# A change to a kernel

A Trainium2 kernel in Tile. Each change is traced through the code before it is run; then its result is given, and at the end why.

## The inputs

From the reference program:

~~~python
kernel_name = 'mk_perceiver_d1_seqx_r2_412ca3'
~~~

The reference program's inputs, by name, type and shape:

~~~text
x: float32 [16, 64, 512]
ctx_1024: float32 [16, 512, 512]
mask_BxS2_bf1: bool [16, 512]
L0_xattn_g_x: float32 [512]
L0_xattn_b_x: float32 [512]
L0_xattn_g_l: float32 [512]
L0_xattn_b_l: float32 [512]
L0_xattn_w_q: float32 [512, 512]
L0_xattn_w_kv: float32 [512, 1024]
L0_xattn_w_out: float32 [512, 512]
L0_xattn_g_o: float32 [512]
L0_xattn_b_o: float32 [512]
L0_attn_Wq: float32 [512, 512]
L0_attn_Wk: float32 [512, 512]
L0_attn_Wv: float32 [512, 512]
L0_attn_Wo: float32 [512, 512]
L0_attn_lambda_q1: float32 [32]
L0_attn_lambda_k1: float32 [32]
L0_attn_lambda_q2: float32 [32]
L0_attn_lambda_k2: float32 [32]
L0_attn_ln_w: float32 [64]
L0_attn_ln_b: float32 [64]
L0_ffn_w_gate: float32 [1408, 512]
L0_ffn_w_up: float32 [1408, 512]
L0_ffn_w_down: float32 [512, 1408]
~~~

## The kernel

This version passes the check below. Parts that the changes do not touch are left out, as marked.

~~~python
# ... lines 1 to 5 stand in the diff
from concourse.masks import make_identity
from concourse._compat import with_exitstack
F32 = mybir.dt.float32
F32R = mybir.dt.float32r
U32 = mybir.dt.uint32
U8 = mybir.dt.uint8
AF = mybir.ActivationFunctionType
ALU = mybir.AluOpType
AX = mybir.AxisListType
PSUM = bass.MemoryType.PSUM
DRAM = bass.MemoryType.DRAM
P = 128
D = 512
KC = D // P
B = 16
S = 64
N = 512
NJ = N // P
NT = B * S // P
FF = 1408
NF = FF // P
BLK = 16
CHUNKS = [(at, min(D, FF - at)) for at in range(0, FF, D)]
MASKED = 3.0e38
BIG = 3.4e38
# ... lines 31 to 36 stand in the diff
def f32(t):
    return t.bitcast(F32)
class Common:
    def __init__(self, ctx, tc):
        nc = tc.nc
        self.tc, self.nc = tc, nc
        const = ctx.enter_context(tc.tile_pool(name="const", bufs=1))
        self.const = const
        self.ident = const.tile([P, P], F32, tag="ident", name="ident")
        make_identity(nc, self.ident)
        self.mhalf = const.tile([P, 8], F32, tag="mhalf", name="mhalf")
# ... lines 48 to 53 stand in the diff
        self.slots = ctx.enter_context(tc.tile_pool(name="slots", bufs=1))
        self.ps_mm = ctx.enter_context(tc.tile_pool(name="ps_mm", bufs=3, space=PSUM))
        self.ps_tr = ctx.enter_context(tc.tile_pool(name="ps_tr", bufs=2, space=PSUM))
        self.ps_sim = ctx.enter_context(tc.tile_pool(name="ps_sim", bufs=1, space=PSUM))
        self.ps_av = ctx.enter_context(tc.tile_pool(name="ps_av", bufs=1, space=PSUM))
    def slot(self, n, name, dt=F32R, shape=(P, KC, D)):
        return self.slots.tile(list(shape), dt, tag=f"s{n}", name=name)
    def mm(self, name):
        return self.ps_mm.tile([P, D], F32, tag="mm", name=name)
    def tr(self, name):
        return self.ps_tr.tile([P, D], F32, tag="tr", name=name)
    def product(self, ps, parts, ks, start=True, stop=True):
        terms = [(0, 2), (0, 3), (1, 2)]
        n, last = 0, len(terms) * len(ks) - 1
        for i, j in terms:
            for k in ks:
                p = parts(k)
                self.nc.tensor.matmul(
                    ps, lhsT=p[i], rhs=p[j], start=start and n == 0, stop=stop and n == last
                )
                n += 1
    def split(self, hi, lo, src, by=None):
        self.nc.scalar.copy(hi, src)
        (by or self.nc.vector).tensor_tensor(lo, src, f32(hi), ALU.subtract)
    def halves(self, raw, hi, lo, src, by=None):
        self.nc.sync.dma_start(raw, src.rearrange("(k p) n -> p k n", p=P))
        for k in range(KC):
            self.split(hi[:, k, :], lo[:, k, :], raw[:, k, :], by)
        return hi, lo
    def rstd(self, var, n, eps, scale, name):
        nc = self.nc
        r = self.small.tile([P, n], F32, tag=f"rstd{n}", name=f"rstd_{name}")
        nc.gpsimd.tensor_scalar(r, var, scale, eps, ALU.mult, ALU.add)
        nc.gpsimd.tensor_tensor(r, r, self.mhalf[:, :n], ALU.pow)
        return r
    def moments(self, src, name, out=None):
        nc = self.nc
        st = self.small.tile([P, 6], F32, tag="st", name=f"st_{name}")
        mv = out if out is not None else self.small.tile([P, 2], F32, tag="mv", name=f"mv_{name}")
        nc.vector.bn_stats(st, src)
        nc.vector.bn_aggr(mv, st)
        r = mv[:, 1:2]
        nc.gpsimd.tensor_scalar(r, r, 1.0, LN_EPS, ALU.mult, ALU.add)
        self.last = nc.gpsimd.tensor_tensor(r, r, self.mhalf[:, :1], ALU.pow).ins
# ... lines 98 to 112 stand in the diff
        def spread(t):
            return t.unsqueeze(2).to_broadcast([P, nb, BLK])
        m = self.small.tile([P, nb], F32, tag="q_m", name=f"qm_{name}")
        s = self.small.tile([P, nb], F32, tag="q_s", name=f"qs_{name}")
        e = pool.tile([P, n], F32, tag=tag, name=f"qe_{name}")
        nc.vector.tensor_reduce(m, blocks(w), AX.X, ALU.max, apply_absolute_value=True)
# ... lines 119 to 132 stand in the diff
    def __init__(self, ctx, tc):
        pool = ctx.enter_context(tc.tile_pool(name="scratch", bufs=1, space=DRAM))
        def dram(name, shape):
            return pool.tile(shape, F32, tag=name, name=name)
        self.q = [dram(f"q_d{g}", [P, GB, KC, 2, S]) for g in range(B // GB)]
        self.k = [dram(f"k_d{g}", [P, GB, KC, 2, S]) for g in range(B // GB)]
        self.v = [dram(f"v_d{p}", [P, D]) for p in range(NT)]
        self.mr = [dram(f"mr_d{b}", [1, 2 * N]) for b in range(B)]
        self.gu = {
            (w, c): dram(f"{w}_d{c}", [P, 2, KC, n])
            for w in ("g", "u")
            for c, (_, n) in enumerate(CHUNKS)
        }
        self.dn = [dram(f"d_d{c}", [P, 2, n // P, D]) for c, (_, n) in enumerate(CHUNKS)]
class Quantise:
    def __init__(self, cm, sc, w1, w2, i):
        self.cm, self.sc, self.w1, self.w2 = cm, sc, w1, w2
        self.jobs = [(w, i["w_gate" if w == "g" else "w_up"], n, None) for n in range(NF) for w in "gu"]
        self.jobs += [("d", i["w_down"], r, c) for c in range(len(CHUNKS)) for r in range(KC)]
        self.jobs.reverse()
        self.ready = []
    def quantise(self, count=1):
        for _ in range(min(count, len(self.jobs))):
            job = which, src, r, c = self.jobs.pop()
# ... lines 157 to 163 stand in the diff
        for _ in range(min(count, len(self.ready))):
            (which, _, r, c), w = self.ready.pop(0)
            nk = KC if c is None else CHUNKS[c][1] // P
            pt = cm.tr(f"qt_{which}_{r}_{c}")
            cm.transpose_chunks(pt, w, nk)
            hl = self.w1.tile([P, 2, KC, P], F32R, tag="q_hl", name=f"qhl_{which}_{r}_{c}")[:, :, :nk, :]
            cm.split(hl[:, 0], hl[:, 1], pt[:, : nk * P].rearrange("p (k n) -> p k n", n=P))
            if which == "d":
                dst = self.sc.dn[c][:, :, :, r * P : (r + 1) * P]
            else:
                cc, off = divmod(r, KC)
                dst = self.sc.gu[which, cc][:, :, :, off * P : (off + 1) * P]
            for h in range(2):
                nc.gpsimd.dma_start(dst[:, h], f32(hl[:, h]))
class Context:
    def __init__(self, cm, sc, i, gx, bx):
        self.cm, self.sc, self.i, self.gx, self.bx = cm, sc, i, gx, bx
        self.nat, self.mv, self.raw, self.mr, self.done = {}, {}, {}, {}, {}
    def load(self, b):
        if b < B:
            self.nat[b] = self.cm.slot(11, f"nat_{b}", F32)
            self.cm.nc.sync.dma_start(self.nat[b], self.i["ctx"][b].rearrange("(p j) d -> p j d", j=NJ))
            self.mv[b] = self.cm.small.tile([P, NJ, 2], F32, tag="cmv", name=f"cmv_{b}")
    def stats(self, b, j):
        if b < B:
            nc = self.cm.nc
            st = self.cm.small.tile([P, 6], F32, tag="st", name=f"cst_{b}_{j}")
            nc.vector.bn_stats(st, self.nat[b][:, j, :])
            nc.vector.bn_aggr(self.mv[b][:, j, :], st)
    def spread(self, b):
        if b >= B:
            return
        cm, nc, mv = self.cm, self.cm.nc, self.mv.pop(b)
        self.nat.pop(b)
        self.raw[b] = cm.slot(10, f"raw_{b}", F32)
        nc.sync.dma_start(self.raw[b], self.i["ctxT"][b].rearrange("(c p) n -> p c n", p=P))
        st = cm.small.tile([P, 2, NJ], F32, tag="mrs", name=f"mrs_{b}")
        nc.gpsimd.tensor_scalar(st[:, 1, :], mv[:, :, 1], 1.0, LN_EPS, ALU.mult, ALU.add)
        nc.gpsimd.tensor_tensor(st[:, 1, :], st[:, 1, :], cm.mhalf[:, :NJ], ALU.pow)
        nc.gpsimd.tensor_copy(st[:, 0, :], mv[:, :, 0])
        with nc.allow_non_contiguous_dma(reason="a few words for each partition"):
            nc.gpsimd.dma_start(self.sc.mr[b].rearrange("o (s p j) -> p (o s) j", s=2, j=NJ), st)
        self.mr[b] = cm.slots.tile([P, 2, N], F32, tag="mr", name=f"mr_{b}")
        nc.sync.dma_start(
            self.mr[b].rearrange("p s t -> p (s t)"), self.sc.mr[b].to_broadcast([P, 2 * N])
        )
    def chunk(self, b, c):
        if b >= B:
            return
        cm, nc = self.cm, self.cm.nc
        if c == 0:
            at = 6 + 2 * (b % 2)
            self.done[b] = cm.slot(at, f"xh_{b}"), cm.slot(at + 1, f"xl_{b}")
        hi, lo = (t[:, c, :] for t in self.done[b])
        t, mr = self.raw[b][:, c, :], self.mr[b]
        g, o = self.gx[:, c : c + 1], self.bx[:, c : c + 1]
        nc.gpsimd.tensor_tensor(t, t, mr[:, 0, :], ALU.subtract)
        nc.vector.scalar_tensor_tensor(t, t, g, mr[:, 1, :], ALU.mult, ALU.mult)
        nc.scalar.activation(hi, t, AF.Identity, bias=o)
        nc.vector.scalar_tensor_tensor(lo, t, o, f32(hi), ALU.add, ALU.subtract)
        if c == KC - 1:
            self.raw.pop(b), self.mr.pop(b)
class CrossWeights:
    def __init__(self, cm, i):
        self.cm, self.i = cm, i
# ... lines 229 to 231 left out
    def load(self, *names):
        nc = self.cm.nc
        with nc.allow_non_contiguous_dma(reason="a vector onto partitions"):
            for name in names:
                t = getattr(self, name.replace("_", ""))
                nc.sync.dma_start(t, self.i[name].rearrange("(c p) -> p c", p=P))
class SelfConstants:
    def __init__(self, cm, i):
        self.cm, self.i = cm, i
        nc, const = cm.nc, cm.const
        self.cos = const.tile([P, HEAD_DIM], F32, tag="cos", name="cos")
        self.sin = const.tile([P, HEAD_DIM], F32, tag="sin", name="sin")
        self.neglam = const.tile([P, 1], F32, tag="neglam", name="neglam")
        self.lnwb = const.tile([P, 2], F32, tag="lnwb", name="lnwb")
    def load(self):
        cm, nc, i = self.cm, self.cm.nc, self.i
        nc.sync.dma_start(self.cos, i["cos"])
        nc.sync.dma_start(self.sin, i["sin"])
        lv = cm.const.tile([P, 4, HEAD_DIM], F32, tag="lv", name="lv")
        for n, name in enumerate(("lq1", "lq2", "lk1", "lk2")):
            nc.sync.dma_start(lv[:, n, :], i[name].partition_broadcast(P))
        nc.vector.tensor_tensor(lv[:, :2, :], lv[:, :2, :], lv[:, 2:, :], ALU.mult)
        dots = cm.const.tile([P, 2], F32, tag="dots", name="dots")
        nc.vector.tensor_reduce(dots, lv[:, :2, :], AX.X, ALU.add)
        nc.scalar.activation(dots, dots, AF.Exp)
        nc.vector.tensor_tensor(self.neglam, dots[:, 1:2], dots[:, 0:1], ALU.subtract)
        nc.vector.tensor_scalar(self.neglam, self.neglam, -LAMBDA_INIT, None, ALU.add)
        with nc.allow_non_contiguous_dma(reason="a vector onto partitions"):
            for n, name in enumerate(("ln_w", "ln_b")):
                for h in range(2):
                    nc.sync.dma_start(
                        self.lnwb[h * S : (h + 1) * S, n : n + 1],
                        i[name].rearrange("(p o) -> p o", o=1),
                    )
        nc.vector.tensor_scalar_mul(self.lnwb, self.lnwb, 1.0 - LAMBDA_INIT)
def latents(tc, cm, sc, i, cw, cx, sa):
    with ExitStack() as ctx:
        _latents(ctx, tc, cm, sc, i, cw, cx, sa)
def _latents(ctx, tc, cm, sc, i, cw, cx, sa):
    nc = tc.nc
    pool = ctx.enter_context(tc.tile_pool(name="l_1", bufs=1, reuse_waits="tile"))
    for p in range(GT):
        nc.sync.dma_start(cm.x[p], i["x"][p * P : (p + 1) * P, :])
    def weight(name, hi, lo, src, by=None):
        for k in range(KC):
            raw = pool.tile([P, D], F32, tag="raw", bufs=6, name=f"raw_{name}_{k}")
            nc.sync.dma_start(raw, src[k * P : (k + 1) * P, :])
            cm.split(hi[:, k, :], lo[:, k, :], raw, by)
        return hi, lo
    wq_h = pool.tile([P, KC, D], F32R, tag="wqh", name="wqh")
    wq_l = pool.tile([P, KC, D], F32R, tag="wql", name="wql")
    w_k = cw.w_k = cm.slot(0, "wkh"), cm.slot(1, "wkl")
# ... lines 284 to 294 stand in the diff
            lns[g] = tuple(
                pool.tile([P, KC, GT * P], F32R, tag=f"ln{h}", bufs=2, name=f"ln{h}_{g}") for h in "hl"
            )
        pt = cm.tr(f"lt_{p}")
        cm.transpose_chunks(pt, zs.pop(p), KC)
# ... lines 300 to 309 stand in the diff
    def by_latent(ps):
        return ps.rearrange("p (b q) -> p b q", q=S)
    def queries(g):
        hi, lo = lns[g]
        st = pool.tile([P, GB, KC, 2, S], F32R, tag="qst", bufs=2, name=f"qst_{g}")
        for m in range(KC):
            cols = slice(m * P, (m + 1) * P)
            ps = cm.mm(f"lq_{g}_{m}")[:, : GT * P]
            cm.product(
                ps, lambda k: (wq_h[:, k, cols], wq_l[:, k, cols], hi[:, k, :], lo[:, k, :]), range(KC)
            )
            src = by_latent(ps)
            nc.scalar.mul(st[:, :, m, 0, :], src, S**-0.5)
            nc.vector.scalar_tensor_tensor(
                st[:, :, m, 1, :], src, S**-0.5, f32(st[:, :, m, 0, :]), ALU.mult, ALU.subtract
            )
        nc.gpsimd.dma_start(sc.q[g], f32(st))
    def keys(g):
        hi, lo = lns[g]
        st = pool.tile([P, GB, KC, 2, S], F32R, tag="kst", bufs=1, name=f"kst_{g}")
        for m in range(KC):
            cols = slice(m * P, (m + 1) * P)
            ps = cm.mm(f"lk_{g}_{m}")[:, : GT * P]
            cm.product(
                ps,
# ... lines 335 to 337 left out
            cm.split(st[:, :, m, 0, :], st[:, :, m, 1, :], by_latent(ps))
        nc.gpsimd.dma_start(sc.k[g], f32(st))
    def values(g):
        hi, lo = lns[g]
        for n in range(GT):
            p = g * GT + n
            rows = slice(n * P, (n + 1) * P)
            ps = cm.mm(f"lv_{p}")
            cm.product(
                ps,
                lambda k: (hi[:, k, rows], lo[:, k, rows], w_v[0][:, k, :], w_v[1][:, k, :]),
                range(KC),
            )
# ... lines 351 to 361 stand in the diff
    for g in range(last + 1):
        nxt = range((g + 1) * GT, min((g + 2) * GT, NT))
        for p in nxt:
            nc.sync.dma_start(cm.x[p], i["x"][p * P : (p + 1) * P, :])
        if g == 0:
            with tc.issue_after(cm.last):
# ... lines 368 to 376 stand in the diff
        values(g)
        if g == 0:
            for j in range(NJ):
                cx.stats(0, j)
            cx.spread(0)
            cx.load(1)
# ... lines 383 to 390 stand in the diff
    cx.spread(1)
    cx.load(2)
def cross_attention(tc, cm, sc, i, cw, cx, w1, w2, att):
    nc = tc.nc
    quant = Quantise(cm, sc, w1, w2, i)
    w_k, w_v, w_o = cw.w_k, cw.w_v, cw.w_o
    masks, qs = [], []
    for e in range(2):
# ... lines 399 to 437 stand in the diff
            ps,
            lambda k: (w_k[0][:, k, cols], w_k[1][:, k, cols], hi[:, k, :], lo[:, k, :]),
            range(KC),
        )
        kT = (w1, w2)[m % 2].tile([P, 2, N + S], F32R, tag=f"kT{m % 2}", name=f"kT_{b}_{m}")
        cm.split(kT[:, 0, ctx_cols], kT[:, 1, ctx_cols], ps)
        nc.vector.tensor_copy(kT[:, :, lat_cols], f32(st["kl"][:, m, :, :]))
        st["k", m] = kT
    def values(b, t):
        hi, lo = cx.done[b]
        cols = slice(t * P, (t + 1) * P)
        ps = cm.mm(f"pv_{b}_{t}")
        cm.product(
            ps,
# ... lines 452 to 454 left out
        v = w1.tile([P, D], F32, tag="v", bufs=4, name=f"v_{b}_{t}")
        nc.scalar.copy(v, ps)
        state[b]["v"].append(v)
    def softmax(b, m):
        st = state[b]
        e = b % 2
        q, kT = qs[e], st.pop(("k", m))
        ps = cm.ps_sim.tile([P, 2, D], F32, tag="sim", name=f"sim_{b}_{m}")
        half = (N + S) // 2
        for h in range(2):
            cols = slice(h * half, (h + 1) * half)
            cm.product(
                ps[:, h, :half],
# ... lines 468 to 511 stand in the diff
            for h in range(2):
                half = slice(h * S, (h + 1) * S)
                at = (2 * m + h) * S
                nc.tensor.matmul(
                    st["av"][half, m, :],
                    lhsT=w[:, half],
                    rhs=v[:, at : at + S],
# ... lines 519 to 521 left out
    def collect(b):
        p, e = divmod(b, 2)
        st = state.pop(b)
        rt = cm.small.tile([P, KC], F32, tag="rt", name=f"rt_{b}")
        nc.vector.reciprocal(rt, st["tot"])
        if e == 0:
            state["o", p] = w1.tile([P, KC, 2, S], F32, tag="o", bufs=2, name=f"o_{p}")
        o = state["o", p]
        for h in range(2):
            rows = slice(h * S, (h + 1) * S)
            nc.vector.tensor_tensor(
                o[e * S : (e + 1) * S, :, h, :],
                st["av"][rows],
                rt[rows].unsqueeze(2).to_broadcast([S, KC, S]),
                ALU.mult,
            )
# ... lines 538 to 544 stand in the diff
        ol = w2.tile([P, KC, P], F32R, tag="ol", name=f"ol_{p}")
        cm.split(oh, ol, pt.rearrange("p (k n) -> p k n", n=P))
        state["oT", p] = oh, ol
    def out_product(p):
        oh, ol = state.pop(("oT", p))
        po = cm.mm(f"po_{p}")
        cm.product(
            po, lambda k: (oh[:, k, :], ol[:, k, :], w_o[0][:, k, :], w_o[1][:, k, :]), range(KC)
        )
        z = w2.tile([P, D], F32, tag="one", name=f"oz_{p}")
        cm.normalize(z, po, f"o_{p}")
        nc.gpsimd.tensor_tensor(z, z, rows_o["g_o"], ALU.mult)
        nc.gpsimd.tensor_tensor(z, z, rows_o["b_o"], ALU.add)
        nc.gpsimd.tensor_tensor(cm.x[p], cm.x[p], z, ALU.add)
        cm.moments(cm.x[p], f"a_{p}", cm.x_mv[:, p, :])
    begin(0)
    for b in range(B):
        done = (b - 2) // 2 if b >= 2 and b % 2 == 0 else None
        for m in range(KC):
            keys(b, m)
            if m >= 1:
                softmax(b, m - 1)
# ... lines 567 to 575 stand in the diff
        begin(b + 1)
        for t in range(NJ):
            values(b, t)
            if t == 0:
                softmax(b, KC - 1)
            if t <= 1:
                turn(b, t + 2)
            if t == 2:
                turn_latents(b)
            cx.stats(b + 2, t)
            if t < (3 if b % 4 == 0 else 2):
                quant.quantise()
        cx.spread(b + 2)
        cx.load(b + 3)
# ... lines 590 to 595 left out
    out_turn(NT - 1)
    att.project(0, "Wk")
    out_product(NT - 1)
class SelfAttention:
    def __init__(self, cm, i, sa, w1, w2):
        self.cm, self.nc, self.i, self.sa, self.w1, self.w2 = cm, cm.nc, i, sa, w1, w2
        self.k_bd, self.w_bd, self.W, self.st = [], [], {}, {}
# ... lines 603 to 605 left out
    def weight(self, name, at):
        cm = self.cm
        raw = cm.slot(10, f"{name}r", F32)
        self.W[name] = cm.halves(
            raw, cm.slot(at, f"{name}h"), cm.slot(at + 1, f"{name}l"), self.i[name], self.nc.gpsimd
        )
    def begin(self):
        cm, w1 = self.cm, self.w1
        self.k_bd.append(self.zeros(cm.slot(11, "k_bd0", F32, (P, 2, KC, 4, S))))
        self.weight("Wq", 6)
        self.weight("Wk", 0)
        for n in range(2):
            tag = ("four1", "kT0")[n]
            self.w_bd.append(self.zeros(w1.tile([P, 8, P], F32, tag=tag, name=f"w_bd{n}")))
        self.norm(0)
        self.norm(1)
        self.turn(0)
        self.weight("Wv", 8)
        self.weight("Wo", 2)
        self.k_bd.append(self.zeros(cm.slot(4, "k_bd1", F32, (P, 2, KC, 4, S))))
    def rope(self, ps, name):
        nc, w1, sa = self.nc, self.w1, self.sa
# ... lines 628 to 646 left out
    def norm(self, t):
        cm = self.cm
        z = self.w2.tile([P, D], F32, tag="tri", bufs=3, name=f"z_{t}")
        cm.normalize(z, cm.x[t], f"a_{t}", cm.x_mv[:, t, :])
        self.st["z", t] = z
    def turn(self, t):
        cm, w2 = self.cm, self.w2
        pt = cm.tr(f"zt_{t}")
        cm.transpose_chunks(pt, self.st.pop(("z", t)), KC)
        zh = w2.tile([P, KC, P], F32R, tag="two_h", bufs=2, name=f"zh_{t}")
        zl = w2.tile([P, KC, P], F32R, tag="two_l", bufs=2, name=f"zl_{t}")
        cm.split(zh, zl, pt.rearrange("p (k n) -> p k n", n=P))
        self.st["zT", t] = zh, zl
    def project(self, t, name):
        zh, zl = self.st["zT", t]
        ps = self.cm.mm(f"{name}_{t}")
# ... lines 663 to 672 left out
    def turn_qk(self, t):
        cm, nc = self.cm, self.nc
        pt = cm.tr(f"kt_{t}")
        cm.transpose_chunks(pt, self.st.pop(("Wk", t)), KC)
        for s in range(4):
            rows = slice(s * 32, (s + 1) * 32)
            dst = self.k_bd[t % 2][rows, :, :, s, :].rearrange("p e c t -> p c e t")
            nc.scalar.copy(dst, pt[rows].rearrange("p (c e t) -> p c e t", c=KC, e=2))
        pt = cm.tr(f"qt_{t}")
        cm.transpose_chunks(pt, self.st.pop(("Wq", t)), KC)
        qT = self.w1.tile([P, KC, P], F32, tag="q_e", name=f"qT_{t}")
        nc.scalar.copy(qT, pt.rearrange("p (k n) -> p k n", n=P))
        self.st["qT", t] = qT
    def scores(self, t):
        qT = self.st.pop(("qT", t))
        ps = self.cm.ps_sim.tile([P, KC, 4 * S], F32, tag="sim", name=f"sc_{t}")
        for c in range(KC):
            for e in range(2):
                rows = slice(e * S, (e + 1) * S)
# ... lines 692 to 699 left out
    def softmax(self, t):
        nc, small = self.nc, self.cm.small
        sc = self.st.pop(("sc", t))
        def spread(a):
            return a.unsqueeze(2).to_broadcast([P, 16, S])
# ... lines 705 to 708 left out
        nc.scalar.activation(ex, ex, AF.Exp, scale=HEAD_DIM**-0.25)
# ... lines 710 to 712 left out
        second = sm.rearrange("p (h c) -> p h c", c=2)[:, :, 1]
        nc.vector.tensor_scalar_mul(second, second, self.sa.neglam)
        nc.vector.tensor_tensor(ex, ex, spread(sm), ALU.mult)
        both = ex.rearrange("p (h c) t -> p h c t", c=2)
        for e, by in enumerate((nc.vector, nc.gpsimd)):
            rows = slice(e * S, (e + 1) * S)
            by.tensor_tensor(
                self.w_bd[t % 2][rows, :, rows], both[rows, :, 0, :], both[rows, :, 1, :], ALU.add
            )
    def turn_w(self, t):
        cm, nc = self.cm, self.nc
        wb = self.w_bd[t % 2]
        wbT = self.w2.tile([P, 8, P], F32, tag="four0", name=f"wbT_{t}")
        for g in range(2):
            half = slice(4 * g, 4 * g + 4)
            pt = cm.tr(f"wt_{t}_{g}").rearrange("p (h n) -> p h n", n=P)
            for h in range(4):
                nc.tensor.transpose(pt[:, h, :], wb[:, 4 * g + h, :], cm.ident)
            nc.scalar.copy(wbT[:, half, :], pt)
        self.st["wT", t] = wbT
    def weigh(self, t):
        cm, nc = self.cm, self.nc
        v, wbT = self.st.pop(("v", t)), self.st.pop(("wT", t))
# ... lines 736 to 744 left out
        o = self.w1.tile([P, 8, S], F32, tag="oh", name=f"on_{t}")
        nc.scalar.activation(o, po, AF.Square)
        ms = cm.small.tile([P, 8], F32, tag="ms", name=f"ms_{t}")
        nc.vector.tensor_reduce(ms, o, AX.X, ALU.add)
        r = cm.rstd(ms, 8, RMS_EPS, 1.0 / S, f"o_{t}")
        nc.vector.tensor_tensor(o, po, r.unsqueeze(2).to_broadcast([P, 8, S]), ALU.mult)
        self.st["o", t] = o
    def turn_o(self, t):
        cm, nc, sa = self.cm, self.nc, self.sa
        o = self.st.pop(("o", t))
        pt = cm.tr(f"ot_{t}")
        cm.transpose_chunks(pt, o.rearrange("p h d -> p (h d)"), KC)
        oT = self.w2.tile([P, KC, P], F32, tag="ol", name=f"oT_{t}")
        nc.scalar.activation(
            oT,
            pt.rearrange("p (k n) -> p k n", n=P),
            AF.Identity,
# ... lines 762 to 769 stand in the diff
    def out(self, t):
        cm = self.cm
        oh, ol = self.st.pop(("oT", t))
        ps = cm.mm(f"wo_{t}")
        wh, wl = self.W["Wo"]
        cm.product(
            ps, lambda k: (oh[:, k, :], ol[:, k, :], wh[:, k, :], wl[:, k, :]), range(KC)
        )
        self.nc.vector.tensor_tensor(cm.x[t], ps, cm.x[t], ALU.add)
    def rest(self, then):
        for n in range(NT + 3):
            now = n < NT
            if 0 < n < NT:
                self.project(n, "Wq")
            if 0 <= n - 2 < NT:
                self.weigh(n - 2)
            if 0 < n < NT:
                self.project(n, "Wk")
            if n + 1 < NT:
                self.turn(n + 1)
            if 0 <= n - NT < 2:
# ... lines 791 to 796 stand in the diff
            if 0 <= n - 2 < NT:
                self.turn_o(n - 2)
            if now:
                self.scores(n)
                self.softmax(n)
            if 0 <= n - 1 < NT:
                self.turn_w(n - 1)
            if n + 2 < NT:
                self.norm(n + 2)
class FeedForward:
    def __init__(self, tc, cm, sc, w2, out):
        self.tc, self.cm, self.nc, self.sc, self.w2, self.out = tc, cm, tc.nc, sc, w2, out
        self.W, self.st = {}, {}
        self.steps = [(t, c) for t in range(2) for c in range(2)] + [(t, 2) for t in range(2)]
        self.steps += [(t, c) for t in range(2, NT) for c in range(len(CHUNKS))]
    def weights(self, c, pool=None):
        at = {
            ("g", 0): (10, 5),
            ("u", 0): (6, 7),
            ("d", 0): (0, 1),
            ("g", 1): (8, 9),
            ("u", 1): (11, 4),
            ("d", 1): (2, 3),
        }
        for w in ("g", "u", "d"):
            src = self.sc.dn[c] if w == "d" else self.sc.gu[w, c]
            for h in range(2):
                shape = list(src.shape)[:1] + list(src.shape)[2:]
                name = f"{w}T{c}{h}"
                if pool is None:
                    t = self.cm.slot(at[w, c][h], name, F32R, shape)
                else:
                    t = pool.tile(shape, F32R, tag=name, name=name)
                self.nc.sync.dma_start(f32(t), src[:, h])
                self.W[w, c, h] = t
    def norm(self, t):
# ... lines 833 to 845 stand in the diff
        t, c = s
        xh, xl = self.st["x", t]
        wh, wl = self.W[w, c, 0], self.W[w, c, 1]
        self.cm.product(
            ps, lambda k: (xh[:, k, :], xl[:, k, :], wh[:, k, :], wl[:, k, :]), range(KC)
        )
    def gate(self, n, s):
        cm = self.cm
        t, c = s
        width = CHUNKS[c][1]
        if n % 2:
            both = cm.ps_sim.tile([P, 2, D], F32, tag="sim", name=f"gu_{t}_{c}")
            self.st["gu", s] = [both[:, w, :width] for w in range(2)]
        else:
            self.st["gu", s] = [cm.mm(f"{w}_{t}_{c}")[:, :width] for w in "gu"]
        self.half(s, "g", self.st["gu", s][0])
    def up(self, s):
        nc, w2 = self.nc, self.w2
        t, c = s
        width = CHUNKS[c][1]
        pg, pu = self.st.pop(("gu", s))
        self.half(s, "u", pu)
        h = w2.tile([P, D], F32, tag="tri", bufs=3, name=f"h_{t}_{c}")[:, :width]
        nc.scalar.activation(h, pg, AF.Silu)
        nc.vector.tensor_tensor(h, pu, h, ALU.mult)
        self.cm.fp4(w2, h, width, f"h_{t}_{c}", tag="one")
        self.st["h", s] = h
    def turn_h(self, s):
        cm, w2 = self.cm, self.w2
# ... lines 875 to 877 left out
        pt = cm.tr(f"ht_{t}_{c}")
        cm.transpose_chunks(pt, self.st.pop(("h", s)), nk)
        hh = w2.tile([P, KC, P], F32R, tag="two_h", bufs=2, name=f"hh_{t}_{c}")[:, :nk, :]
        hl = w2.tile([P, KC, P], F32R, tag="two_l", bufs=2, name=f"hl_{t}_{c}")[:, :nk, :]
        cm.split(hh, hl, pt[:, :n].rearrange("p (k n) -> p k n", n=P))
        self.st["hT", s] = hh, hl
    def down(self, s):
        cm, nc = self.cm, self.nc
        t, c = s
        nk = CHUNKS[c][1] // P
        last = c == len(CHUNKS) - 1
        if c == 0:
            if t == 1:
                self.st["dn", t] = cm.mm(f"dn_{t}")
            else:
                self.st["dn", t] = cm.ps_av.tile([P, D], F32, tag="av", name=f"dn_{t}")
        ps = self.st["dn", t]
        hh, hl = self.st.pop(("hT", s))
        wh, wl = self.W["d", c, 0], self.W["d", c, 1]
        cm.product(
            ps,
# ... lines 899 to 901 left out
            stop=last,
        )
        if last:
            y = self.w2.tile([P, D], F32, tag="ol", name=f"y_{t}")
            nc.vector.tensor_tensor(y, ps, cm.x[t], ALU.add)
            nc.sync.dma_start(self.out[t * P : (t + 1) * P, :], y)
    def before(self, n):
        if n == 0:
            self.weights(0)
# ... lines 911 to 918 stand in the diff
        if s:
            self.gate(n, s)
        if 0 <= n - 2 < len(self.steps):
            self.turn_h(self.steps[n - 2])
        if s:
            self.up(s)
            if s in ((0, 0), (1, 0)) or (s[1] == 2 and 2 <= s[0] < NT - 2):
                self.norm(s[0] + 2)
        if 0 <= n - 3:
            self.down(self.steps[n - 3])
# ... lines 929 to 937 stand in the diff
    cm = Common(ctx, tc)
    sc = Scratch(ctx, tc)
    cw = CrossWeights(cm, i)
    cx = Context(cm, sc, i, cw.gx, cw.bx)
    sa = SelfConstants(cm, i)
    latents(tc, cm, sc, i, cw, cx, sa)
    w2 = ctx.enter_context(tc.tile_pool(name="work_2", bufs=1, reuse_waits="tile"))
    ff = FeedForward(tc, cm, sc, w2, out)
    with tc.tile_pool(name="work_1", bufs=1, reuse_waits="tile") as w1:
        att = SelfAttention(cm, i, sa, w1, w2)
        cross_attention(tc, cm, sc, i, cw, cx, w1, w2, att)
        att.rest(ff.before)
    ff.rest(ctx.enter_context(tc.tile_pool(name="f_w", bufs=1, reuse_waits="tile")))
_INS = {
    "x": "x",
    "ctx": "ctx_1024",
    "mask": "mask_BxS2_bf1",
    "g_x": "L0_xattn_g_x",
    "b_x": "L0_xattn_b_x",
    "g_l": "L0_xattn_g_l",
    "b_l": "L0_xattn_b_l",
    "w_q": "L0_xattn_w_q",
# ... lines 960 to 977 left out
def _rope_tables():
    import numpy as np
# ... lines 980 to 1011 left out
~~~

## The check

Each version is built for the chip and then run in the instruction-level simulator with its race detector on. The run must end, and the outputs must be finite and agree with the reference within bounds. A version can fail by a data race, a semaphore race, a deadlock, NaN or inf, wrong values, a read of memory that it has not written, or a refusal by the build. The simulator fills memory that was never written with NaN and refuses most reads of bytes that still belong to an earlier tile. Tile gives a tile its slot at its first write; tiles of one tag take their slots in the order in which the code first writes them, while other ready work may be reordered; a deadlock over slots is found when the kernel is built.

## Change 1, to the kernel above

~~~diff
--- before.py
+++ after.py
@@ -1,5 +1,5 @@
 import math
-from contextlib import ExitStack
+from contextlib import ExitStack, contextmanager
 import concourse.bass as bass
 import concourse.tile as tile
 from concourse import mybir
@@ -31,6 +31,8 @@
 LN_EPS = 1e-5
 RMS_EPS = 1e-8
 HEAD_DIM = 32
+FIRST = 1
+SECOND = 1
 LAMBDA_INIT = 0.8 - 0.6 * math.exp(-0.3 * 12)
 MAGIC = 1.5 * 2.0**22
 SHADE = 2.0**-21
@@ -48,6 +50,8 @@
         nc.gpsimd.memset(self.mhalf, -0.5)
         self.mmagic = const.tile([P, 1], F32, tag="mmagic", name="mmagic")
         nc.gpsimd.memset(self.mmagic, -MAGIC)
+        self.masked = const.tile([P, 1], F32, tag="masked", name="masked")
+        nc.gpsimd.memset(self.masked, -MASKED)
         self.x_mv = const.tile([P, NT, 2], F32, tag="x_mv", name="x_mv")
         self.x = [const.tile([P, D], F32, tag=f"x{t}", name=f"x{t}") for t in range(NT)]
         self.small = ctx.enter_context(tc.tile_pool(name="small", bufs=4))
@@ -98,15 +102,17 @@
         return mv
     def normalize(self, dst, src, name, mv=None):
         mv = self.moments(src, name) if mv is None else mv
-        self.nc.vector.tensor_scalar(dst, src, mv[:, 0:1], mv[:, 1:2], ALU.subtract, ALU.mult)
+        return self.nc.vector.tensor_scalar(
+            dst, src, mv[:, 0:1], mv[:, 1:2], ALU.subtract, ALU.mult
+        ).ins
     def transpose_chunks(self, pt, src, n):
         for c in range(n):
             self.nc.tensor.transpose(
                 pt[:, c * P : (c + 1) * P], src[:, c * P : (c + 1) * P], self.ident
             )
-    def fp4(self, pool, w, n, name, by=None, tag="q_e"):
+    def fp4(self, pool, w, n, name, first=None, second=None, tag="q_e"):
         nc = self.nc
-        by = by or nc.vector
+        first, second = ((nc.vector, nc.gpsimd)[bool(by)] for by in (first, second))
         nb = n // BLK
         def blocks(t):
             return t.rearrange("p (n b) -> p n b", b=BLK)
@@ -119,14 +125,14 @@
         nc.vector.tensor_scalar(s, m, 1.0 / 6.0, 1e-12, ALU.mult, ALU.max)
         nc.vector.tensor_scalar(m, s, 1.0 + SHADE, None, ALU.mult)
         nc.vector.reciprocal(m, m)
-        by.tensor_tensor(blocks(w), blocks(w), spread(m), ALU.mult)
+        first.tensor_tensor(blocks(w), blocks(w), spread(m), ALU.mult)
         nc.vector.tensor_scalar(
             e.bitcast(U32), w.bitcast(U32), 0x7F800000, None, ALU.bitwise_and
         )
         nc.scalar.activation(e, e, AF.Relu, bias=self.mmagic, scale=MAGIC)
         nc.vector.scalar_tensor_tensor(w, e, MAGIC, w, ALU.add, ALU.add)
         nc.vector.scalar_tensor_tensor(w, w, MAGIC, e, ALU.subtract, ALU.subtract)
-        by.tensor_tensor(blocks(w), blocks(w), spread(s), ALU.mult)
+        second.tensor_tensor(blocks(w), blocks(w), spread(s), ALU.mult)
 GB = 4
 GT = GB // 2
 class Scratch:
@@ -157,7 +163,7 @@
             at, n = (0, D) if c is None else CHUNKS[c]
             w = self.w2.tile([P, D], F32, tag="tri", bufs=3, name=f"qw_{which}_{r}_{c}")[:, :n]
             self.cm.nc.sync.dma_start(w, src[r * P : (r + 1) * P, at : at + n])
-            self.cm.fp4(self.w1, w, n, f"{which}_{r}_{c}")
+            self.cm.fp4(self.w1, w, n, f"{which}_{r}_{c}", FIRST, SECOND)
             self.ready.append((job, w))
     def store(self, count=1):
         cm, nc = self.cm, self.cm.nc
@@ -284,11 +290,13 @@
     w_v = cw.w_v = cm.slot(2, "wvh"), cm.slot(3, "wvl")
     cw.w_o = cm.slot(4, "woh"), cm.slot(5, "wol")
     lns, zs = {}, {}
-    def norm(p):
-        z = pool.tile([P, D], F32, tag="lz", bufs=3, name=f"lz_{p}")
-        cm.normalize(z, cm.x[p], f"la_{p}")
-        cm.normalize(z, z, f"lb_{p}")
-        zs[p] = z
+    def norm(*tiles):
+        for p in tiles:
+            zs[p] = pool.tile([P, D], F32, tag="lz", bufs=4, name=f"lz_{p}")
+            cm.normalize(zs[p], cm.x[p], f"la_{p}")
+        for p in tiles:
+            last = cm.normalize(zs[p], zs[p], f"lb_{p}")
+        return last
     def turn(p):
         g, n = divmod(p, GT)
         if n == 0:
@@ -300,10 +308,7 @@
         ln = pool.tile([P, KC, P], F32, tag="ln", bufs=2, name=f"ln_{p}")
         for k in range(KC):
             src, scale, bias = pt[:, k * P : (k + 1) * P], cw.gl[:, k : k + 1], cw.bl[:, k : k + 1]
-            if g == 0 and k % 2:
-                nc.vector.tensor_scalar(ln[:, k, :], src, scale, bias, ALU.mult, ALU.add)
-            else:
-                nc.scalar.activation(ln[:, k, :], src, AF.Identity, bias=bias, scale=scale)
+            nc.scalar.activation(ln[:, k, :], src, AF.Identity, bias=bias, scale=scale)
         hi, lo = (t[:, :, n * P : (n + 1) * P] for t in lns[g])
         nc.vector.tensor_copy(hi, ln)
         nc.vector.tensor_tensor(lo, ln, f32(hi), ALU.subtract)
@@ -351,11 +356,9 @@
             vst = pool.tile([P, D], F32, tag="vst", bufs=2, name=f"vst_{p}")
             nc.scalar.copy(vst, ps)
             nc.gpsimd.dma_start(sc.v[p], vst)
-    cw.load("g_l", "b_l")
-    for n in range(GT):
-        norm(n)
-    weight("wq", wq_h, wq_l, i["w_q"])
-    cw.load("g_x", "b_x")
+    with tc.issue_after(norm(*range(GT))):
+        weight("wq", wq_h, wq_l, i["w_q"])
+    cw.load("g_l", "b_l", "g_x", "b_x")
     for n in range(GT):
         turn(n)
     last = NT // GT - 1
@@ -368,9 +371,9 @@
                 weight("wk", *w_k, i["w_kv"][:, :D], nc.gpsimd)
                 weight("wv", *w_v, i["w_kv"][:, D:], nc.gpsimd)
             cx.load(0)
+        if nxt:
+            norm(*nxt)
         queries(g)
-        for p in nxt:
-            norm(p)
         keys(g)
         for p in nxt:
             turn(p)
@@ -383,8 +386,9 @@
         elif g == 1:
             weight("wo", *cw.w_o, i["w_out"], nc.gpsimd)
         elif g == 2:
-            for c in range(KC):
-                cx.chunk(0, c)
+            with tc.issue_after(cm.last):
+                for c in range(KC):
+                    cx.chunk(0, c)
             sa.load()
     for j in range(NJ):
         cx.stats(1, j)
@@ -399,39 +403,42 @@
         t = (w2, w1)[e].tile([P, KC, 2, P], F32R, tag=f"four{e}", name=f"q{e}")
         nc.gpsimd.memset(f32(t), 0.0)
         qs.append(t)
-        t = w1.tile([P, N + S], F32, tag=f"mask{e}", name=f"mask{e}")
+        t = w1.tile([P, S + N + S], F32, tag=f"mask{e}", name=f"mask{e}")
         nc.gpsimd.memset(t, 0.0)
         masks.append(t)
     rows_o = {}
     for name in ("g_o", "b_o"):
         rows_o[name] = w2.tile([P, D], F32, tag=name, name=name)
         nc.gpsimd.dma_start(rows_o[name], i[name].partition_broadcast(P))
-    def columns_of(e):
-        return slice(S * (1 - e), S * (1 - e) + N), slice(N * e, N * e + S)
+    def columns_of(m):
+        return (slice(S, S + N), slice(0, S)) if m % 2 else (slice(0, N), slice(N, N + S))
     state = {}
     def begin(b):
         if b >= B:
             return
         p, e = divmod(b, 2)
         g, n = divmod(b, GB)
-        ctx_cols, _ = columns_of(e)
         mu = w1.tile([P, N], U8, tag="mu", name=f"mu_{b}")
         nc.sync.dma_start(mu, i["mask"][b : b + 1, :].to_broadcast([P, N]))
-        nc.vector.tensor_scalar(masks[e][:, ctx_cols], mu, 1.0, MASKED, ALU.subtract, ALU.mult)
+        nc.scalar.activation(masks[e][:, S : S + N], mu, AF.Identity, bias=cm.masked, scale=MASKED)
         for h in range(2):
             rows = slice(h * S, (h + 1) * S)
             nc.sync.dma_start(f32(qs[e][rows, :, :, rows]), sc.q[g][rows, n])
         kl = w2.tile([P, KC, 2, S], F32R, tag="two_h", bufs=2, name=f"kl_{b}")
         nc.sync.dma_start(f32(kl), sc.k[g][:, n])
-        if e == 0:
-            vl = w2.tile([P, D], F32, tag="two_l", bufs=2, name=f"vl_{p}")
-            nc.sync.dma_start(vl, sc.v[p])
-            state["vl", p] = vl
-        state[b] = dict(kl=kl, v=[], tot=cm.small.tile([P, KC], F32, tag="tot", name=f"tot_{b}"))
+        vl = w2.tile([P, D], F32, tag="two_l", bufs=2, name=f"vl_{b}")
+        nc.gpsimd.memset(vl, 0.0)
+        for h in range(2):
+            dst, src = (
+                r.rearrange("p (n two c) -> p n two c", two=2, c=P)[:, :, h, :]
+                for r in (vl[h * S : (h + 1) * S], sc.v[p][e * S : (e + 1) * S])
+            )
+            nc.sync.dma_start(dst, src)
+        state[b] = dict(kl=kl, vl=vl, v=[], tot=cm.small.tile([P, KC], F32, tag="tot", name=f"tot_{b}"))
     def keys(b, m):
         hi, lo = cx.done[b]
         st = state[b]
-        ctx_cols, lat_cols = columns_of(b % 2)
+        ctx_cols, lat_cols = columns_of(m)
         cols = slice(m * P, (m + 1) * P)
         ps = cm.mm(f"pk_{b}_{m}")
         cm.product(
@@ -468,44 +475,46 @@
                 lambda k: (q[:, m, 0, :], q[:, m, 1, :], kT[:, 0, cols], kT[:, 1, cols]),
                 range(1),
             )
-        pr = w1.tile([P, N + S], F32, tag="pr", bufs=4, name=f"pr_{b}_{m}")
+        if m % 2 == 0:
+            st["pr"] = w1.tile([P, 2, N + S], F32, tag="pr", bufs=2, name=f"pr_{b}_{m}")
+        pr = st["pr"][:, m % 2, :]
+        first = S * (1 - m % 2)
+        mask = masks[e][:, first : first + N + S]
         least = cm.small.tile([P, 1], F32, tag="least", name=f"least_{b}_{m}")
         def two(t):
             return t.rearrange("p (h n) -> p h n", h=2)
         nc.vector.tensor_tensor_reduce(
-            two(pr), ps[:, :, :half], two(masks[e]), -1.0, BIG, ALU.add, ALU.min, least
+            two(pr), ps[:, :, :half], two(mask), -1.0, BIG, ALU.add, ALU.min, least
         )
         nc.scalar.activation(
             pr, pr, AF.Exp, bias=least, scale=-1.0, accum_out=st["tot"][:, m : m + 1]
         )
-        st["pr", m] = pr
+        st["pr", m] = st["pr"]
     def turn(b, m):
         st = state[b]
-        ctx_cols, _ = columns_of(b % 2)
-        pr = st["pr", m]
+        ctx_cols, _ = columns_of(m)
+        pr = st["pr", m][:, m % 2, :]
         prT = w1.tile([P, NJ, P], F32, tag="prT", bufs=4, name=f"prT_{b}_{m}")
         pt = cm.tr(f"prt_{b}_{m}")
         cm.transpose_chunks(pt, pr[:, ctx_cols], NJ)
         nc.scalar.copy(prT, pt.rearrange("p (j q) -> p j q", q=P))
         st["prT", m] = prT
     def turn_latents(b):
-        st, e = state[b], b % 2
-        rows = slice(e * S, (e + 1) * S)
-        prl = w1.tile([P, KC, P], F32, tag="prl", name=f"prl_{b}")
-        pt = cm.tr(f"prlt_{b}").rearrange("p (m q) -> p m q", q=P)
-        for m in range(KC):
-            pr = st.pop(("pr", m))
-            nc.tensor.transpose(pt[:, m, :], pr[:, e * (N - S) : e * (N - S) + P], cm.ident)
-        nc.scalar.copy(prl[rows], pt[rows])
-        st["prl"] = prl[rows]
+        st = state[b]
+        prl = w1.tile([P, 2, P], F32, tag="prl", name=f"prl_{b}")
+        pt = cm.tr(f"prlt_{b}")[:, : 2 * P].rearrange("p (n q) -> p n q", q=P)
+        for n in range(2):
+            pr = st.pop(("pr", 2 * n)).rearrange("p m t -> p (m t)")
+            st.pop(("pr", 2 * n + 1))
+            nc.tensor.transpose(pt[:, n, :], pr[:, N : N + P], cm.ident)
+        nc.scalar.copy(prl, pt)
+        st["prl"] = prl
     def weigh(b, m):
-        p, e = divmod(b, 2)
         st = state[b]
         prT = st.pop(("prT", m))
         if m == 0:
             st["av"] = cm.ps_av.tile([P, KC, S], F32, tag="av", name=f"av_{b}")
-        rows = slice(e * S, (e + 1) * S)
-        lat = (st["prl"][:, m, :], state["vl", p][rows])
+        lat = (st["prl"][:, m // 2, :], st["vl"])
         pairs = [(prT[:, j, :], st["v"][j]) for j in range(NJ - 1)]
         pairs += [lat, (prT[:, NJ - 1, :], st["v"][NJ - 1])]
         for n, (w, v) in enumerate(pairs):
@@ -538,7 +547,6 @@
         cx.done.pop(b)
     def out_turn(p):
         o = state.pop(("o", p))
-        state.pop(("vl", p))
         pt = cm.tr(f"ot_{p}")
         cm.transpose_chunks(pt, o.rearrange("p m h d -> p (m h d)"), KC)
         oh = w1.tile([P, KC, P], F32R, tag="oh", name=f"oh_{p}")
@@ -567,9 +575,9 @@
             if m >= 2:
                 turn(b, m - 2)
             cx.chunk(b + 1, m)
-            if m == 1 and done is not None:
+            if m == 2 and done is not None:
                 out_turn(done)
-            if m == 2 and done is not None:
+            if m == 3 and done is not None:
                 out_product(done)
             if m >= 1:
                 quant.store()
@@ -762,8 +770,8 @@
             bias=sa.lnwb[:, 1:2],
             scale=sa.lnwb[:, 0:1],
         )
-        oh = self.w1.tile([P, KC, P], F32R, tag="pr", bufs=4, name=f"oh_{t}")
-        ol = self.w1.tile([P, KC, P], F32R, tag="pr", bufs=4, name=f"ol_{t}")
+        oh = self.w1.tile([P, KC, P], F32R, tag="pr", bufs=2, name=f"oh_{t}")
+        ol = self.w1.tile([P, KC, P], F32R, tag="pr", bufs=2, name=f"ol_{t}")
         nc.scalar.copy(oh, oT)
         nc.gpsimd.tensor_tensor(ol, oT, f32(oh), ALU.subtract)
         self.st["oT", t] = oh, ol
@@ -791,6 +799,8 @@
                 then(n - NT)
             if 0 <= n - 3:
                 self.out(n - 3)
+            if n == NT + 1:
+                then(2)
             if now:
                 self.turn_qk(n)
                 self.project(n, "Wv")
@@ -833,13 +843,13 @@
         cm, w2 = self.cm, self.w2
         z = w2.tile([P, D], F32, tag=("g_o", "b_o")[t % 2], name=f"fz_{t}")
         cm.normalize(z, cm.x[t], f"f_{t}")
-        cm.fp4(w2, z, D, f"x_{t}", self.nc.gpsimd, tag="one")
+        cm.fp4(w2, z, D, f"x_{t}", True, True, tag="one")
         self.st["z", t] = z
     def turn(self, t):
         cm, w2 = self.cm, self.w2
         pt = cm.tr(f"xt_{t}")
         cm.transpose_chunks(pt, self.st.pop(("z", t)), KC)
-        both = w2.tile([P, 2, KC, P], F32R, tag=("kT1", "four0")[t % 2], name=f"fx_{t}")
+        both = w2.tile([P, 2, KC, P], F32R, tag=("kT1", "fx1")[t % 2], name=f"fx_{t}")
         cm.split(both[:, 0], both[:, 1], pt.rearrange("p (k n) -> p k n", n=P))
         self.st["x", t] = both[:, 0], both[:, 1]
     def half(self, s, w, ps):
@@ -911,8 +921,9 @@
             self.norm(0)
             self.norm(1)
             self.turn(0)
-        else:
+        elif n == 1:
             self.weights(1)
+            self.turn(1)
         self.step(n)
     def step(self, n):
         s = self.steps[n] if n < len(self.steps) else None
@@ -929,9 +940,8 @@
         if s and (s == (1, 2) or (s[1] == 1 and 2 <= s[0] < NT - 1)):
             self.turn(s[0] + 1)
     def rest(self, pool):
-        self.turn(1)
         self.weights(2, pool)
-        for n in range(2, len(self.steps) + 3):
+        for n in range(3, len(self.steps) + 3):
             self.step(n)
 @with_exitstack
 def kernel_body(ctx: ExitStack, tc: tile.TileContext, i: dict, out: bass.AP):
~~~

### Trace

1. The hunks, in order.
- Import of `contextmanager`; constants `FIRST = SECOND = 1`.
- New const tile `masked` [P,1] = -MASKED.
- `normalize` returns its instruction; `fp4` takes two engine flags; `quantise` sends both multiplies to GpSimd.
- Latents `norm(*tiles)`: tag `lz` bufs 3 to 4, two passes; `turn` always uses ScalarE.
- `wq` under `issue_after`; `cw.load` merged; `norm(*nxt)` moved before `queries`; `cx.chunk(0, c)` under `issue_after(cm.last)`.
- Masks [P,576] to [P,640]; `columns_of` keyed by m; mask written by ScalarE; `vl` per batch in `two_l`, memset plus two DMAs.
- `pr` [P,2,576] bufs 2; `turn_latents` makes two transposes; `weigh` uses all 128 partitions.
- `out_turn` at m=2, `out_product` at m=3.
- Self-attention `oh`, `ol` in `pr` bufs 2; `then(2)` at n=NT+1.
- Feed-forward: odd `fx` tiles to new tag `fx1`; `turn(1)` into `before(1)`; `rest` starts at 3.

2. `fp4`. `first.tensor_tensor(blocks(w), blocks(w), spread(m), ALU.mult)` on GpSimd: `w` comes from `w2`, `m` and `s` from `small`, all SBUF, so the operands are legal there.

3. Latents. Both `lz` tiles of a group are popped by `turn(p)` in the same trip; 2 live of 4 slots. `cw.load("g_l", "b_l", "g_x", "b_x")` precedes the first `turn(n)` and `cx.chunk`. Does `issue_after` close a cycle? The target is the second `normalize` of tile 1, which depends on `x` loads and moments only, not on `wq`. At g=2 `cm.last` is the GpSimd pow from `norm(6, 7)`, earlier in the code and independent of `chunk`. Both edges point backward in program order.

4. Mask value. mu=1: 1·3e38 − 3e38 = 0; mu=0: −3e38; the old form (mu−1)·MASKED gives the same. `masked` is memset in `Common` before `begin(0)`. The input is U8 on ScalarE; the Trainium skill does not say whether ACTIVATE takes uint8. This stays an open risk.

5. Mask columns. Written: 64..576; 0..64 and 576..640 hold the memset zeros. m=0: `first` = 64, view 64..640 = context 512 then 64 zeros; `columns_of(0)` = context 0..512, latents 512..576. m=1: `first` = 0, view 0..576 = zeros then context; `columns_of(1)` = context 64..576, latents 0..64. The layouts agree, and the upper bound 640 equals the tile width.

6. Latent weights. Flattened `pr` is 1152 wide; `pr[:, N : N + P]` = 512..640 = latents of m=2n (512..576) followed by latents of m=2n+1 (576+0..64). After the transpose, partitions 0..63 are latent keys of the even m, 64..127 of the odd m. `vl` viewed as n=2, two=2, c=128: partitions 0..63 receive columns 0..128 and 256..384 (m=0,2), partitions 64..127 receive 128..256 and 384..512 (m=1,3), both from rows `e*S` of `sc.v[p]`. `weigh` with `at = (2*m+h)*S`: m=0 reads columns 0..128, upper partitions zero, so only the even half counts; m=1 reads 128..256, lower zero; m=3 reads `prl[:, 1]` and 384..512, upper half live. The discarded half holds finite exponentials, so the product with zero is zero. The memset writes all of `vl`, and Tile orders the DMAs after it. `pt` is read over 256 columns, both written.

7. `pr` slots in cross-attention. Tiles A (m=0,1) and B (m=2,3) per batch. `st["pr", m] = st["pr"]` keeps the right tile: at `turn(b, 1)` (m=3) entry 1 is still A. All readers, ending with `turn_latents(b)` at t=2, precede `softmax(b+1, 0)`. `turn_latents` follows `softmax(b, 3)` at t=0, so B is complete. Two slots suffice.

8. `two_l` slots. `vl_{b+1}` is written in `begin(b + 1)` while `vl_b` is live; it needs the slot of `vl_{b-1}`. The calls of `weigh` are in lines left out. By the printed lines, `out_turn(done)` in even batch b needs `state["o", done]`, so the odd batch b−1 was weighed and collected by then, and `st["prT"]`, `v` with bufs 4 force `weigh(b−1)` before `values(b)` reuses `v`. `begin(b+1)` directly precedes `values(b, 0)`, which puts `weigh(b−1)` ahead of it. At the end `begin(16)` returns; `vl_14`, `vl_15` remain. `att.begin` calls `turn(0)`, whose `zl_0` takes the slot of `vl_14`, already free; `zl_1` comes in `rest`, after the last weigh.

9. Moved `out_turn`, `out_product`. `oh` in `w1`, `ol` in `w2`, one slot each, produced at m=2 and consumed at m=3 of the same batch. The `mm` tile `po` is released by the VectorE normalize, which waits on nothing later.

10. Self-attention `pr`, bufs 2. Trip n: `self.out(n - 3)` reads `oh_{n-3}`, `ol_{n-3}`, then `turn_o(n - 2)` writes the next pair. n=2 writes pair 0, n=3 reads it and writes pair 1, n=9 writes pair 7, n=10 reads it. Reader precedes the next writer in the code each time.

11. Feed-forward order. Steps 0..5: (0,0),(0,1),(1,0),(1,1),(0,2),(1,2). n=8: `before(0)`; n=9: `before(1)`, then `out(6)`, then `before(2)` runs only `step(2)`; `rest` resumes at 3, so no step is lost or doubled. `turn(1)` reads `z_1` from `before(0)`. Old tag `four0` would clash with `wbT_7` (written n=8, read n=9); `fx1` avoids it. `fx_3` is written at step (2,1), after (1,2) has read `fx_1`.

12. PSUM `mm`, 3 slots. n=8: g00, u00, `wo_5`. n=9: `step(1)` uses `sim`; `wo_6`, then g10, u10, each reusing a slot whose readers are earlier. n=10: `wo_7` takes the slot of `wo_6`. `dn_1` at step 5 is as before. `step(2)` also runs `turn_h((0,0))`, `norm(3)` (`x[3]` final since n=6; tag `b_o` freed by `turn(1)`), and no `down`. It needs weights of chunk 0 only, slots 10, 5, 6, 7.

13. Tags `tri`, `two_h`. `h00`, `h01`, `h10` fill 3 `tri` slots; `h11` at step 3 reuses that of `h00`, read at step 2. `hh00` (step 2) and `hh01` (step 3, before `down(0)`) fill 2 slots; `hh10` follows `down(0)`. The last `zh_7` was read at n=7.

14. Space per partition. `pr`: 4×2304 = 2×4608 = 9216, unchanged. Masks +512 bytes, `prl` −1024, `fx1` +4096 in `work_2`, `lz` +2048 in `l_1`, `masked` one padded tile. Net about +3.6 KiB in the attention phase and +4 KiB beside `f_w`. Several tile shapes are in lines left out, so the total cannot be formed.

15. Weighing. No fault was followed to a failure. Possible ones, in order: a refusal for SBUF space from `fx1`, a refusal of the U8 activation, a slot cycle through `two_l`. The riskiest new access is `weigh` reading all 128 partitions of `vl`; `nc.gpsimd.memset(vl, 0.0)` closes it. The forecast is a pass.

Verdict before the run: it passes the check (chance of passing: 69 in 100).

### Result

The version passed the check.

## Why change 1 passed

A near version failed with a data race:

~~~text
PsumBankConflict: PSUM bank conflict (core 0): PE WRITE(av_0_1498) and the earlier PE WRITE(av_0_1498) both use PSUM bank 7, partitions 0-31, and nothing orders them: the earlier instruction is PE instruction #657 and engine PE is only synchronized with PE instructions through #650. PSUM collision: two Tensor Engine matmuls from different row tiles (stationary operands at SBUF partitions 0 and 64, tiling mode 64x64) write the same PSUM bank quadrant (partitions 0-63 and 0-63) without ordering. The PE array runs different row tiles of one tiling mode concurrently; on trn2 this is NRT error 1004 (PSUM_COLLISION) at 4 or more fp32 columns per matmul and silently wrong sums at 1-2 columns.
[cut]
~~~

From that version to this one (the hunks that bear on the fault; 12 others are left out):

~~~diff
--- before.py
+++ after.py
@@ -423,6 +428,11 @@
         nc.sync.dma_start(f32(kl), sc.k[g][:, n])
         vl = w2.tile([P, D], F32, tag="two_l", bufs=2, name=f"vl_{b}")
+        nc.gpsimd.memset(vl, 0.0)
         for h in range(2):
-            nc.sync.dma_start(vl[h * S : (h + 1) * S, :], sc.v[p][e * S : (e + 1) * S, :])
+            dst, src = (
+                r.rearrange("p (n two c) -> p n two c", two=2, c=P)[:, :, h, :]
+                for r in (vl[h * S : (h + 1) * S], sc.v[p][e * S : (e + 1) * S])
+            )
+            nc.sync.dma_start(dst, src)
         state[b] = dict(kl=kl, vl=vl, v=[], tot=cm.small.tile([P, KC], F32, tag="tot", name=f"tot_{b}"))
     def keys(b, m):
@@ -505,6 +515,5 @@
         if m == 0:
             st["av"] = cm.ps_av.tile([P, KC, S], F32, tag="av", name=f"av_{b}")
-        rows = slice(m % 2 * S, (m % 2 + 1) * S)
-        lat = (st["prl"][rows, m // 2, :], st["vl"][rows])
+        lat = (st["prl"][:, m // 2, :], st["vl"])
         pairs = [(prT[:, j, :], st["v"][j]) for j in range(NJ - 1)]
         pairs += [lat, (prT[:, NJ - 1, :], st["v"][NJ - 1])]
~~~

The exposed place is the latent matmul in `weigh`. It writes `st["av"][half, m, :]`, and `av` is [P,4,64] fp32, 1024 bytes, so all four m share one PSUM bank.

The near version used `rows = slice(m % 2 * S, (m % 2 + 1) * S)`, so its 64-row operands started at partition 0 for even m and 64 for odd m. These are the two row tiles of the message, both writing partitions 0-63 of bank 7 in `av_0_1498`. The pair is likely h=0 of m=0 and m=1.

The message states the rule, and the Trainium skill, "PSUM — Partial Sum Buffer", agrees: different row tiles of one tiling mode must not write one bank and quadrant unordered, even at different columns.

`lat = (st["prl"][:, m // 2, :], st["vl"])` contracts over all 128 partitions from partition 0, so no second row tile exists. `nc.gpsimd.memset(vl, 0.0)` and the two DMAs into `[:, :, h, :]` leave zeros under the other m's probabilities, which keeps the sum right.

The kernel before the change also sliced rows, but by `e * S`, so the 64-row latent matmuls into each `av_{b}` tile all used one row tile. The next batch's tile waited for the single `ps_av` slot. A chip run of either version: not run.

The trace in hindsight. Step 6 decided the values and step 15 named the right access, but neither considered the row-tile bank conflict that the 128-partition `lat` prevents.

Step 11 is false in "Old tag `four0` would clash with `wbT_7`": in trip n=9, `self.weigh(n - 2)` consumes `wbT_7` before `then(n - NT)` reaches `turn(1)`.

Step 8 inferred the `weigh` and `att.begin` calls from left-out lines. Step 12 assumed that self-attention's `weigh` takes no `mm` tile. Step 14 formed no total, and its net is slightly off: 512 − 1024 + 4096 = 3584 bytes is 3.5 KiB, not 3.6.

The result settles all three doubts for build and simulator: SBUF space, the U8 activation, the `two_l` cycle. The U8 activation on a chip: not run.

To carry over. When a change moves a matmul's operands to other start partitions, list the row tile of every matmul that writes one PSUM tile, and check that two row tiles of one tiling mode never write the same bank and quadrant unordered. Where all 128 partitions are used instead, check that the unwanted half of one operand is written with zeros and the other operand is finite there.
